# A change to a kernel

A Trainium2 kernel in raw Bass. Each change is traced through the code before it is run; then its result is given, and at the end why.

## The inputs

The reference program's inputs, by name, type and shape:

~~~text
x: float32 [50000, 128]
src: int32 [50000]
dst: int32 [50000]
edge_type_32: int32 [50000]
L0_gnn_Wl: float32 [128, 128]
L0_gnn_Wr: float32 [128, 128]
L0_gnn_att: float32 [4, 32]
L0_gnn_bias_conv: float32 [128]
L0_gnn_gn_weight: float32 [128]
L0_gnn_gn_bias: float32 [128]
L0_gnn_gn_mean_scale: float32 [128]
L1_gnn_basis: float32 [2, 4, 128, 128]
L1_gnn_comp: float32 [2, 32, 4]
L1_gnn_loop_w: float32 [2, 128, 128]
L1_gnn_bias: float32 [2, 128]
~~~

## The kernel

This version passes the check below. Parts that the changes do not touch are left out, as marked.

~~~python
from contextlib import ExitStack
import concourse.bass as bass
from concourse import mybir
F32 = mybir.dt.float32
I32 = mybir.dt.int32
ALU = mybir.AluOpType
ACT = mybir.ActivationFunctionType
AX = mybir.AxisListType
P = 128
D = 128
H = 4
C = D // H
BASES = 4
RELS = 32
LAYERS = 2
N = 50000
E = 50000
NT = 13
GROUP = NT * P
NG = N // GROUP
# ... lines 21 to 40 left out
CHAINS = 4
ROWS = 100
TE = 125
TILES_E = CHAINS * ROWS
GAP = 256
SLOTS = TE + 1
WIDE = D + 2 * H + 1
WIDTHS = (WIDE, D, D)
W_ROWS = N + CHAINS * GAP + P
RING = 6
YBANKS = (1, 2, 3, 4, 7)
QUADS = NODE_TILES // 4 + 1
PAIRS = QUADS // 2
BATCHES = (PAIRS + 1) // 2
def quad_tiles(q):
    return min(4, NODE_TILES - 4 * q)
def tile_rows(b):
    return P if b < NODE_TILES - 1 else TAIL
# ... lines 59 to 66 left out
    def did(self, ins):
        ins.then_inc(self.sem, 1)
        self.n += 1
    def wait(self, upto=None):
        at = self.base + (self.n if upto is None else upto)
        self.eng.wait_ge(self.sem, at if self.turns is None else self.turns * self.per + at)
def in_pairs(eng, pair, rounds, steps=None):
    before = steps.n if steps else 0
# ... lines 75 to 97 left out
def node_rows(dram, i, s, rows, tiles):
    if rows == P:
        part = dram[bass.ds((2 * i + s) * GROUP, GROUP), :]
    else:
        part = dram[NG * GROUP:N, :]
    return part.rearrange("(p t) d -> p (t d)", t=tiles)
def gnn_kernel(nc, x, src, dst, etype, Wl, Wr, att, bias_conv, gn_weight, gn_bias, gn_mean_scale,
               basis, comp, loop_w, bias, out):
    ctx = ExitStack()
    with ctx:
# ... lines 108 to 115 left out
        x1_d = nc.dram_tensor("x1_d", [N, D], F32).ap()
        w_d = [nc.dram_tensor(f"w{l}_d", [W_ROWS, WIDTHS[l]], F32).ap() for l in range(LAYERS + 1)]
# ... lines 118 to 120 left out
        h1_d = nc.dram_tensor("h1_d", [N, D], F32).ap()
# ... lines 122 to 156 left out
        join = sb("join", [1, 8, H])
# ... lines 158 to 166 left out
        tile_base = sb("tile_base", [P, 4])
# ... lines 168 to 172 left out
        end_at = sb("end_at", [1, 1], I32)
        tile_at = sb("tile_at", [P, 4], I32)
        node_at = sb("node_at", [P, 4], I32)
# ... lines 176 to 180 left out
        ident = sb("ident", [P, P])
        ones = sb("ones", [P, P])
# ... lines 183 to 202 left out
        work = [sb(f"work{k}", [P, NT * (D + 2 * H) if k < 14 else 8 * D]) for k in range(16)]
        def tiles_of(k, tiles=NT, width=D):
            return work[k][:, 0:tiles * width].rearrange("p (t d) -> p t d", d=width)
        psum = [ctx.enter_context(nc.psum_tensor(f"bank{k}", [P, 512], F32)) for k in range(8)]
        cleared = sem("cleared")
        tables_in = sem("tables_in")
        weights_in = sem("weights_in")
# ... lines 210 to 214 left out
        stage_done = sem("stage_done")
# ... lines 216 to 231 left out
        zero_ok, zero_out, join_in, join_arg, join_exp, join_ok, join_out = (
            sem("zero_ok"), sem("zero_out"), sem("join_in"), sem("join_arg"), sem("join_exp"), sem("join_ok"), sem("join_out"))
        pair_sel, ag_cp, ag_arg, ag_exp, cv_ok, cv_sq, cv_mm = (
            sem("pair_sel"), sem("ag_cp"), sem("ag_arg"), sem("ag_exp"), sem("cv_ok"), sem("cv_sq"), sem("cv_mm"))
# ... lines 236 to 243 left out
        rowt_out, dlast_out, dlast_in, tile_ok, tile_in = (
            sem("rowt_out"), sem("dlast_out"), sem("dlast_in"), sem("tile_ok"), sem("tile_in"))
        comp_zero, comp_in = sem("comp_zero"), sem("comp_in")
        r = ({n: sem(f"r_{n}") for n in (
# ... lines 248 to 250 left out
            | {n: [sem(f"r_{n}{k}") for k in range(3)] for n in ("h_in", "nh_out")}
            | {n: [sem(f"r_{n}{k}") for k in range(RING)] for n in ("n_in", "nw_in")}
# ... lines 253 to 272 left out
        merged_counts = {n: [v // (1 + stage_of_norm[n]) for v in counts_before(0)[n]] for n in ("n_in", "nh_out")}
        def alone(eng):
            eng.sem_inc(passed, 1)
# ... lines 276 to 281 stand in the diff
        block = ctx.enter_context(nc.Block())
        below, dlast_b = (work[k][:, 0:TILES_E] for k in (2, 3))
        tile_node, fresh, rank = (tile_f[:, k, :, :] for k in range(3))
        dlast = chain_f[0:ROWS, 7, :]
        hot = [quad_of[:, 1024:1536] for quad_of in (work[10], work[12])]
        hot_t = [work[13][:, k * 512:(k + 1) * 512] for k in range(2)]
        node_row = work[13][:, 1024:1536].rearrange("p (g w) -> p g w", g=4)
# ... lines 289 to 291 left out
        def quad(k, s, width=D):
            return work[k][:, s * 4 * width:(s + 1) * 4 * width].rearrange("p (t d) -> p t d", d=width)
        def packed(q, width):
            return quad((5, 0)[q % RING // 3], q % 3, width)
        def h_rows(q):
            return quad((6, 1)[q % RING // 3], q % 3)
# ... lines 298 to 313 left out
        def addresses(eng, row, least=0):
            return nc.values_load_multi_w_load_instructions(
                row, engines=[eng.engine], min_val=least, max_val=N + CHAINS * GAP,
                skip_runtime_bounds_check_because="a rank is below the number of edges, plus a gap for each chain")[1]
        def load_packed(eng, l, q, first, last):
            last = min(last, quad_tiles(q))
            if first < last:
                for t, at in zip(range(first, last), addresses(eng, node_at[q:q + 1, first:last])):
                    eng.dma_start(packed(q, WIDTHS[l + 1])[:, t, :], w_d[l + 1][bass.ds(at, P), :]).then_inc(r["nw_in"][q % RING], 16)
        def wait_packed(eng, l, q):
            before = counts_before(l)["nw_in"][q % RING]
            eng.wait_ge(r["nw_in"][q % RING], before + 64 * (q // RING) + 16 * quad_tiles(q))
        def wait_rows(eng, l, q):
            before = counts_before(l)["n_in"][q % RING]
            eng.wait_ge(r["n_in"][q % RING], before + (32 if l == 1 else 16) * (q // RING + (2 if q == QUADS - 1 else 1)))
        def wait_own(eng, l, q):
            before, turn = counts_before(l)["n_in"][q % RING], q // RING
            eng.wait_ge(r["n_in"][q % RING], before + (32 if l == 1 else 16) * turn + 16 * (2 if q == QUADS - 1 else 1))
# ... lines 332 to 339 left out
        def run_quad(dram, q, tile, load):
            whole = min(4, (N - 4 * q * P) // P)
            pairs = [(tile[:, 0:whole, :], dram[4 * q * P:(4 * q + whole) * P, :].rearrange("(p t) d -> p t d", t=whole))]
            if whole < quad_tiles(q):
                pairs.append((tile[0:TAIL, whole, :], dram[N - TAIL:N, :]))
            return [(a, b) if load else (b, a) for a, b in pairs]
        def run_rows(dram, q, tile, load):
            return (node_quad if q == QUADS - 1 else run_quad)(dram, q, tile, load)
# ... lines 348 to 354 stand in the diff
        @block.sync
        def _(sp):
            def load_tables(src_a, dst_a, etype_a, into):
                for k, a in enumerate((src_a, dst_a, etype_a)):
                    sp.dma_start(raw[:, k, :, :], a.rearrange("(c i p) -> i c p", c=CHAINS, p=TE)).then_inc(into, 16)
                sp.dma_start(before_i[1:ROWS, 0:1], dst_a[TE - 1:TE - 1 + (ROWS - 1) * TE]
                             .rearrange("(i p) -> i p", p=TE)[:, 0:1], allow_slow_non_contiguous=True).then_inc(into, 16)
# ... lines 362 to 367 left out
            sp.dma_start(w_lr[:, 0:D], Wl).then_inc(weights_in, 16)
            sp.dma_start(w_lr[:, D:2 * D], Wr).then_inc(weights_in, 16)
            for tile, row in ((att_b[:, :], att.rearrange("h c -> (h c)")), (conv_b[:, :], bias_conv),
                              (gnw_b[:, :], gn_weight), (gnb_b[:, :], gn_bias), (gms_b[:, :], gn_mean_scale)):
                sp.dma_start(tile, row.partition_broadcast(P)).then_inc(weights_in, 16)
            sp.dma_start(bias_c[:, :], bias.rearrange("l d -> d l"), allow_slow_non_contiguous=True).then_inc(weights_in, 16)
            sp.dma_start(basis_s[:, :, :, :], basis.rearrange("l b k n -> k l b n")).then_inc(weights_in, 16)
            sp.dma_start(loop_s[:, :, :], loop_w.rearrange("l k n -> k l n")).then_inc(weights_in, 16)
# ... lines 376 to 379 left out
            with if_unsorted(sp):
# ... lines 381 to 387 left out
                def show_row(q):
                    after(sp, row_used, q)
                    sp.dma_start(out_idx[:, :], pad_d[bass.ds(q * ET, ET)].partition_broadcast(P)).then_inc(row_in, 16)
# ... lines 391 to 405 left out
            def load(dram, k, into, i, s, rows, tiles):
                sp.dma_start(work[k + s][0:rows, 0:tiles * D], node_rows(dram, i, s, rows, tiles)).then_inc(into[s], 16)
            def save(dram, k, done, i, s, rows, tiles):
                sp.dma_start(node_rows(dram, i, s, rows, tiles), work[k + s][0:rows, 0:tiles * D]).then_inc(done[s], 16)
# ... lines 410 to 420 left out
            def load_own(q):
                if q >= 3:
                    sp.wait_ge(qt_ps, q - 2)
                for to, part in node_quad(x, q, quad(9, q % 3), True):
                    sp.dma_start(to, part).then_inc(q_in[q % 3], 16)
            def save_xl(q):
                sp.wait_ge(ql_cp, q + 1)
                for to, part in node_quad(xl_d, q, quad(11, q % 3), False):
# ... lines 429 to 434 stand in the diff
                    sp.dma_start(w_d[0][bass.ds(at, TE), :], quad(3, i % 3, WIDE)[1:SLOTS, c, :]).then_inc(ew_out[c], 16)
# ... lines 436 to 440 left out
            sp.dma_start(rowt_d[0:TILES_E, :].rearrange("(c i) w -> i c w", c=CHAINS), rowt[:, :, :]).then_inc(rowt_out, 16)
# ... lines 442 to 447 stand in the diff
                if i + 2 < QUADS:
# ... lines 449 to 453 left out
            for c in range(CHAINS):
# ... lines 455 to 464 stand in the diff
                sp.dma_start(head, w_d[0][bass.ds(at, P), :]).then_inc(join_in, 16)
                sp.wait_ge(join_ok, k + 1)
                sp.dma_start(w_d[0][bass.ds(at - GAP, P), :], head).then_inc(join_out, 16)
                sp.wait_ge(join_out, 16 * (k + 1))
            end_stage(sp, 1)
            def load_sums(q):
                if q >= RING:
                    sp.wait_ge(r["m_ps"], q - RING + 1)
                load_packed(sp, -1, q, 0, 3)
            def load_own_rows(q):
                if q // 2 >= 3:
                    sp.wait_ge(cv_ok, q // 2 - 2)
                for to, part in node_quad(xl_d, q, of_pair(own_pair, q), True):
                    sp.dma_start(to, part).then_inc(r["n_in"][q % RING], 16)
            for q in range(QUADS + 8):
                if q < QUADS:
# ... lines 481 to 487 stand in the diff
                for to, part in run_quad(conv_d, q, conv_rows(q), True):
                    sp.dma_start(to, part).then_inc(r["n_in"][q % RING], 16)
                if q >= RING:
# ... lines 491 to 501 stand in the diff
                        if i:
                            sp.wait_ge(r["w_out"][c], was["w_out"][c] + 16 * i)
# ... lines 504 to 513 stand in the diff
                    sp.dma_start(head, w_d[l + 1][bass.ds(at, P), :]).then_inc(r["bridge_in"], 16)
                    sp.wait_ge(r["bridge_ok"], was["bridge_ok"] + k + 1)
                    sp.dma_start(w_d[l + 1][bass.ds(at - GAP, P), :], head).then_inc(r["bridge_out"], 16)
                    sp.wait_ge(r["bridge_out"], was["bridge_out"] + 16 * (k + 1))
                end_stage(sp, 4 + 2 * l)
                def load_group(q):
# ... lines 520 to 527 stand in the diff
                        sp.wait_ge(r["u_ok"], was["u_ok"] + q - RING + 1)
                    for to, part in run_rows(x1_d, q, x_rows(q), True):
                        sp.dma_start(to, part).then_inc(r["n_in"][q % RING], 16)
# ... lines 531 to 537 left out
        def _(pool):
# ... lines 539 to 545 left out
            pool.memset(ones[:, :], 1.0).then_inc(consts, 1)
# ... lines 547 to 560 left out
            pool.sem_inc(consts, 1)
# ... lines 562 to 564 left out
            pool.partition_all_reduce(unsorted[:, 1:2], unsorted[:, 0:1], P, bass.bass_isa.ReduceOp.max).then_inc(order_all, 1)
# ... lines 566 to 582 left out
            for i in range(ROWS):
                if i >= 3:
                    pool.wait_ge(tx_ps, i - 2)
                for c in range(CHAINS):
                    a = c * ROWS + i
                    for k, table in ((0, slot_src), (1, slot_dst)):
                        pool.indirect_dma_start(quad(k, i % 3)[:, c, :], None, x,
                                                bass.IndirectOffsetOnAxis(ap=table[:, a:a + 1], axis=0)).then_inc(e_in[i % 3], 16)
            pool.wait_ge(tile_ok, 1)
            pool.wait_ge(rowt_out, 32)
# ... lines 593 to 599 stand in the diff
                for to, part in node_quad(conv_d, q, of_pair(merged_pair, q), False):
# ... lines 601 to 607 stand in the diff
                if q >= 3:
                    pool.wait_ge(nx_ok, q - 2)
                pool.tensor_scalar(norm[:, k, 1, 0:n], moments[:, k, 0:n, 0], -1.0, None, ALU.mult)
                st.did(pool.tensor_tensor(norm[:, k, 0, 0:n], norm_arg[:, k, 0:n], neg_half[:, 0:n], ALU.pow))
                st.wait()
                pool.tensor_tensor(norm[:, k, 1, 0:n], norm[:, k, 1, 0:n], norm[:, k, 0, 0:n], ALU.mult).then_inc(nx_n, 1)
            def save_nx(q):
                pool.wait_ge(nx_ok, q + 1)
                for to, part in run_quad(x1_d, q, quad(8, q % 3), False):
                    pool.dma_start(to, part).then_inc(r["nh_out"][q % 3], 16)
            for q in range(QUADS + 2):
                if q < QUADS:
                    inverse_row_deviation(q)
                if q >= 2:
# ... lines 622 to 628 stand in the diff
                    if i >= 3:
                        pool.wait_ge(r["t_ps"], was["t_ps"] + i - 2)
                    for c in range(CHAINS):
# ... lines 632 to 638 stand in the diff
                    if q >= 3:
                        pool.wait_ge(r["nh_ok"], was["nh_ok"] + q - 2)
                        pool.wait_ge(r["nd_ok"], was["nd_ok"] + q - 2)
                    pool.tensor_scalar(norm[:, k, 1, 0:n], moments[:, k, 0:n, 0], -1.0, None, ALU.mult)
                    st.did(pool.tensor_tensor(norm[:, k, 0, 0:n], norm_arg[:, k, 0:n], neg_half[:, 0:n], ALU.pow))
                    st.wait()
                    pool.tensor_tensor(norm[:, k, 1, 0:n], norm[:, k, 1, 0:n], norm[:, k, 0, 0:n], ALU.mult).then_inc(r["norm_ok"], 1)
                def save_group(q):
# ... lines 647 to 649 left out
                    for to, part in run_rows((h1_d, out)[l], q, quad(10, q % 3), False):
                        pool.dma_start(to, part).then_inc(r["nh_out"][q % 3], 16)
                lag = (0, 2)[l]
                for q in range(QUADS + lag):
                    if l and q < QUADS:
                        inverse_deviation(q)
                    if q >= lag:
# ... lines 657 to 667 stand in the diff
                for c in range(CHAINS):
                    last = pe.transpose(psum[1 + k][:, c * ROWS:(c + 1) * ROWS], slots[:, k, c, :], ident[0:ROWS, 0:ROWS])
# ... lines 670 to 672 left out
            pe.matmul(psum[0][:, CHAINS:2 * CHAINS], ones[0:ROWS, :], chain_f[0:ROWS, 0, :], start=True, stop=True).then_inc(row_ps, 1)
            pe.wait_ge(slot_ok, 1)
            for k in range(2, 7):
# ... lines 676 to 681 stand in the diff
            def turn_edges(i):
                pe.wait_ge(e_in[i % 3], 128 * (i // 3 + 1))
# ... lines 684 to 687 left out
                for c in range(CHAINS):
                    pe.transpose(A[:, c * P:(c + 1) * P], quad(0, i % 3)[:, c, :], ident[:, :])
# ... lines 690 to 808 left out
            def turn_conv(q):
# ... lines 810 to 812 left out
                for t in range(quad_tiles(q)):
                    rows = tile_rows(4 * q + t)
                    last = pe.transpose(psum[q % 2][:, t * P:t * P + rows], conv_rows(q)[0:rows, t, :], ident[0:rows, 0:rows])
                last.then_inc(nx_t, 1)
            def turn_terms(q):
                to = psum[2 + q % 4]
# ... lines 819 to 821 left out
                for t in range(quad_tiles(q)):
                    rows, at = tile_rows(4 * q + t), slice(t * D, (t + 1) * D)
# ... lines 824 to 832 left out
            for l in range(LAYERS):
                was, width = counts_before(l), D
                per_bank = 4
                def turn(i):
                    pe.wait_ge(r["h_in"][i % 3], was["h_in"][i % 3] + 64 * (i // 3 + 1))
                    if i:
                        pe.wait_ge(r["t_cp"], was["t_cp"] + i)
# ... lines 840 to 842 left out
                def expand(i, c):
                    k = CHAINS * i + c
                    if c == 0:
                        pe.wait_ge(r["t_cp"], was["t_cp"] + i + 1)
# ... lines 847 to 850 left out
                def compact(i):
# ... lines 852 to 856 left out
                    for c in range(CHAINS):
                        o = (c % per_bank) * width
# ... lines 859 to 864 stand in the diff
                    expand(i, 1)
                    if i + 1 < ROWS:
                        turn(i + 1)
                    expand(i, 2)
                    if i >= 2:
                        compact(i - 2)
# ... lines 871 to 895 stand in the diff
                            at = to[:, :].rearrange("d (t p) -> d t p", t=4)[:, :, t * P // 4:(t + 1) * P // 4]
                            last = pe.matmul(at, packed(q, D)[:, t, :], sel.rearrange("r (t p) -> r t p", t=4),
                                             start=False, stop=t == n - 1, skip_group_check=True)
                        else:
                            last = pe.matmul(to[:, t * P:t * P + rows], packed(q, D)[:, t, :], sel[:, 0:rows],
                                             start=False, stop=t == n - 1, skip_group_check=True)
                    last.then_inc(r["m_ps"], 1)
                def turn_back(q):
                    pe.wait_ge(r["th_ok"], was["th_ok"] + q + 1)
                    if q >= 3:
                        pe.wait_ge(r[("nh_ok", "u_ok")[l]], was[("nh_ok", "u_ok")[l]] + q - 2)
                    for t in range(quad_tiles(q)):
# ... lines 908 to 914 stand in the diff
                    if q < QUADS:
# ... lines 916 to 918 left out
                end_stage(pe, 5 + 2 * l)
        @block.scalar
        def _(act):
# ... lines 922 to 1004 left out
            for k in range(CHAINS - 1):
                act.wait_ge(join_arg, k + 1)
                act.activation(join[:, 4:6, :], join[:, 2:4, :], ACT.Exp).then_inc(join_exp, 1)
            end_stage(act, 1)
            def aggregated(q):
                act.wait_ge(r["m_ps"], q + 1)
                if q // 2 >= 4:
                    act.wait_ge(cv_ok, q // 2 - 3)
# ... lines 1013 to 1019 left out
            def share_exps(v):
                n = batch_tiles(v)
                act.wait_ge(ag_arg, v + 1)
                act.activation(shares[:, v % 2, :, 0:n, :], parts[:, v % 2, :, 0:n, :], ACT.Exp).then_inc(ag_exp, 1)
            def squares(q):
                n = quad_tiles(q)
                act.wait_ge(cv_ok, q // 2 + 1)
# ... lines 1027 to 1029 left out
            def last_load(q):
                if q < QUADS:
                    if q >= RING:
                        act.wait_ge(r["m_ps"], q - RING + 1)
# ... lines 1034 to 1036 left out
            for u in range(PAIRS + 4):
# ... lines 1038 to 1044 left out
                    squares(2 * u - 7)
                if u % 2 and u < PAIRS or u == PAIRS - 1:
# ... lines 1047 to 1052 stand in the diff
            act.wait_ge(gc_cp, 1)
            def scaled(q):
# ... lines 1055 to 1058 left out
                act.activation(work[4][:, (q % 3) * 512:(q % 3) * 512 + m], psum[q % 2][:, 0:m], ACT.Identity,
                               bias=gn_cols[:, 1:2], scale=gn_cols[:, 0:1]).then_inc(nx_y, 1)
            def elu_exp(q):
                at = slice((q % 3) * 512, (q % 3) * 512 + quad_columns(q))
                act.wait_ge(nx_m, q + 1)
                act.activation(work[6][:, at], work[5][:, at], ACT.Exp, bias=ones[:, 0:1]).then_inc(nx_e, 1)
            def normalised(q):
# ... lines 1066 to 1068 left out
                for t in range(quad_tiles(q)):
                    rows = tile_rows(4 * q + t)
# ... lines 1071 to 1081 left out
            for l in range(LAYERS):
                was, width = counts_before(l), D
                per_bank = 4
                def turned(i):
# ... lines 1086 to 1088 left out
                    act.activation(quad(1, i % 2), psum[0][:, :].rearrange("p (t d) -> p t d", d=P), ACT.Copy).then_inc(r["t_cp"], 1)
# ... lines 1090 to 1120 left out
                        compacted(i - 2)
                    first_term(i, 3)
# ... lines 1123 to 1135 stand in the diff
                    if q >= 3:
                        act.wait_ge(r["b_ps"], was["b_ps"] + q - 2)
                    act.activation(work[9][:, (q % 3) * 512:(q % 3) * 512 + m], psum[2 + q % 3][:, 0:m], ACT.Tanh,
                                   bias=bias_c[:, l:l + 1]).then_inc(r["th_ok"], 1)
                def normalise(q):
                    k = q % 3
                    act.wait_ge(r["norm_ok"], was["norm_ok"] + q + 1)
                    after(act, r["nh_out"][k], was["nh_out"][k] + 16 * (q // 3))
                    for t in range(2, quad_tiles(q)):
                        rows = tile_rows(4 * q + t)
                        last = act.activation(quad(10, k)[0:rows, t, :], quad(12, k)[0:rows, t, :], ACT.Identity,
                                              bias=norm[0:rows, k, 1, t:t + 1], scale=norm[0:rows, k, 0, t:t + 1])
# ... lines 1148 to 1154 stand in the diff
                    squash(q)
                    if RING <= q + RING - 2 < QUADS:
                        act.wait_ge(r["m_ps"], was["m_ps"] + q - 1)
                    if q + RING - 2 < QUADS:
                        load_packed(act, l, q + RING - 2, 2, 4)
# ... lines 1160 to 1166 left out
        def _(dve):
# ... lines 1168 to 1182 left out
            dve.tensor_reduce(unsorted[0:ROWS, 0:1], backward[:, :, :].rearrange("i c p -> i (c p)"), AX.X, ALU.max).then_inc(order_seen, 1)
            dve.wait_ge(order_all, 1)
            dve.tensor_copy(unsorted_i[:, :], unsorted[:, 1:2]).then_inc(order_known, 1)
            with if_unsorted(dve):
                dst_f, pos, row_f, bound = (work[k][:, 0:ET] for k in range(1, 5))
                shifted = work[5]
                first_id, row_id, part = (fix_s[:, k, 0:1] for k in range(3))
# ... lines 1190 to 1235 left out
            totals, chain_at = chain_f[:, 5, :], chain_f[:, 6, :]
# ... lines 1237 to 1338 left out
            def values(i):
# ... lines 1340 to 1351 left out
                if i:
                    kept = quad(3, (i - 1) % 3, WIDE)[0:1, :, :]
# ... lines 1354 to 1357 left out
                dve.sem_inc(v_ok, 1)
            def hot_types(i):
# ... lines 1360 to 1362 left out
                for k in range(4):
                    last = dve.tensor_tensor(hot[n % 2][:, k * P:(k + 1) * P].rearrange("p (c r) -> p c r", c=CHAINS),
# ... lines 1365 to 1370 stand in the diff
                    maxima(i - 1)
                if 2 <= i <= QUADS + 1:
# ... lines 1373 to 1380 left out
                if i:
                    values(i - 1)
# ... lines 1383 to 1389 stand in the diff
                cont = shared[0:1, c:c + 1]
                of_head = lambda a: a.unsqueeze(1)
                den, top = slice(D, D + H), slice(D + H, D + 2 * H)
                st.did(dve.tensor_scalar(join[:, 0, :], kept[:, 0, top], cont, None, ALU.mult))
                st.did(dve.tensor_scalar(join[:, 6, 0:1], cont, 1.0, LOW, ALU.subtract, ALU.mult))
                st.wait()
                st.did(dve.tensor_scalar(join[:, 0, :], join[:, 0, :], join[:, 6, 0:1], None, ALU.add))
# ... lines 1397 to 1403 left out
                dve.sem_inc(join_arg, 1)
                st.did(dve.tensor_copy(head[:, 0, top], join[:, 1, :]))
                dve.wait_ge(join_exp, k + 1)
                old, new = of_head(join[:, 4, :]), of_head(join[:, 5, :])
                st.did(dve.tensor_tensor(by_head(head[:, :, 0:D]), by_head(head[:, :, 0:D]), per_head(old), ALU.mult))
                st.did(dve.tensor_tensor(head[:, :, den], head[:, :, den], old, ALU.mult))
                st.did(dve.tensor_tensor(by_head(work[4][0:1, 0:D].rearrange("p (t d) -> p t d", t=1)), by_head(kept[:, :, 0:D]),
                                         per_head(new), ALU.mult))
                st.did(dve.tensor_tensor(work[4][0:1, D:D + H], kept[:, 0, den], join[:, 5, :], ALU.mult))
                st.wait()
# ... lines 1414 to 1440 stand in the diff
                was = counts_before(l)
                if q >= 3:
                    dve.wait_ge(r["m_ps"], was["m_ps"] + q - 2)
                order = lane_run if q < QUADS - 1 else lane
                dve.tensor_tensor(quad(8, q % 3)[:, 0:n, :], order[:, :].unsqueeze(1).to_broadcast([P, n, P]),
                                  node_rel[:, 4 * q:4 * q + n].unsqueeze(2).to_broadcast([P, n, P]), ALU.is_equal).then_inc(r["sel_ok"], 1)
            dve.memset(work[12][:, 0:512], 0.0).then_inc(zeroed, 1)
            def pair_matrix(u):
# ... lines 1449 to 1455 left out
                if u >= 2:
                    dve.wait_ge(r["m_ps"], 2 * u - 2)
                dve.tensor_tensor(sel_pair(u), lane[:, :].unsqueeze(1).to_broadcast([P, n, P]),
                                  node_rel[:, 8 * u:8 * u + n].unsqueeze(2).to_broadcast([P, n, P]), ALU.is_equal).then_inc(pair_sel, 1)
# ... lines 1460 to 1559 left out
            def sum_stats(q):
                dve.wait_ge(nx_z, q + 1)
                for t in range(quad_tiles(q)):
                    rows = tile_rows(4 * q + t)
                    last = dve.bn_stats(bn6[0:rows, t, :], psum[2 + q % 4][0:rows, t * D:(t + 1) * D])
                st.did(last)
            def sum_variance(q):
# ... lines 1567 to 1570 left out
                for t in range(n):
                    rows = tile_rows(4 * q + t)
# ... lines 1573 to 1575 left out
                dve.tensor_scalar(norm_arg[:, k, 0:n], moments[:, k, 0:n, 1], EPS, None, ALU.add).then_inc(nx_v, 1)
# ... lines 1577 to 1586 left out
            for l in range(LAYERS):
                was, width = counts_before(l), D
# ... lines 1589 to 1596 left out
                def term(k, b):
# ... lines 1598 to 1603 left out
                    ins = dve.scalar_tensor_tensor(o, psum[YBANKS[k % 5]][:, b * D:(b + 1) * D], coef[:, i, l, c, b:b + 1], o,
                                                   ALU.mult, ALU.add)
                    if b < BASES - 1:
                        st.did(ins)
# ... lines 1608 to 1613 stand in the diff
                            slot_matrix((k + 1) // CHAINS)
                        term(k + 1, 1)
                    if k >= 0:
# ... lines 1617 to 1623 stand in the diff
                    dve.wait_ge(r["bridge_in"], was["bridge_in"] + 16 * (k + 1))
                    dve.scalar_tensor_tensor(head, quad(3, (ROWS - 1) % 3, width)[0:1, c - 1, 0:D], shared[0:1, c:c + 1], head,
                                             ALU.mult, ALU.add).then_inc(r["bridge_ok"], 1)
                end_stage(dve, 4 + 2 * l)
                def rows_back(q):
                    n, k = quad_tiles(q), q % 3
# ... lines 1630 to 1637 left out
                def residual(q):
# ... lines 1639 to 1649 left out
                    dve.tensor_tensor(u[:, 0:whole, :], back[:, 0:whole, :], x_rows(q)[:, 0:whole, :], ALU.add).then_inc(r["u_ok"], 1)
                    dve.wait_ge(r["u_ok"], was["u_ok"] + q + 1)
                    for t in range(n):
                        rows = tile_rows(4 * q + t)
                        last = dve.bn_stats(bn6[0:rows, t, :], u[0:rows, t, :])
                    st.did(last)
                def row_variance(q):
# ... lines 1657 to 1660 left out
                    for t in range(n):
                        rows = tile_rows(4 * q + t)
# ... lines 1663 to 1665 left out
                    dve.tensor_scalar(norm_arg[:, k, 0:n], moments[:, k, 0:n, 1], EPS, None, ALU.add).then_inc(r["var_ok"], 1)
                def normalise_two(q):
                    k = q % 3
                    dve.wait_ge(r["norm_ok"], was["norm_ok"] + q + 1)
                    after(dve, r["nh_out"][k], was["nh_out"][k] + 16 * (q // 3))
                    for t in range(2):
# ... lines 1672 to 1679 stand in the diff
                    if l == 0 and q:
                        rows_back(q - 1)
# ... lines 1682 to 1706 left out
~~~

## The check

Each version is built for the chip and then run in the instruction-level simulator with its race detector on. The run must end, and the outputs must be finite and agree with the reference within bounds. A version can fail by a data race, a semaphore race, a deadlock, NaN or inf, wrong values, a read of memory that it has not written, or a refusal by the build. The simulator fills memory that was never written with NaN and refuses most reads of bytes that still belong to an earlier tile.

## Change 1, to the kernel above

~~~diff
--- before.py
+++ after.py
@@ -276,6 +276,10 @@
         def end_stage(eng, k):
             eng.drain().then_inc(stage_done, 1)
             eng.wait_ge(stage_done, 5 * k)
+        def end_pool_stage(k):
+            pool = nc.gpsimd
+            pool.sem_inc(stage_done, 1)
+            pool.wait_ge(stage_done, 5 * k)
         def if_unsorted(eng):
             eng.wait_ge(order_known, 1)
             return eng.If(eng.value_load(unsorted_i[0:1, 0:1]) > 0)
@@ -348,7 +352,7 @@
         def conv_rows(q):
             return quad((0, 1)[q % RING // 3], q % 3)
         def skip_rows(q):
-            return quad((2, 3)[q % RING // 3], q % 3)
+            return quad((3, 2)[q % RING // 3], q % 3)
         def quad_columns(q):
             return quad_tiles(q) * P - (P - tile_rows(4 * q + quad_tiles(q) - 1))
         edge_rows = lambda a, o=0: a[o:o + FULL_E].rearrange("(p t) -> p t", t=ET)
@@ -429,6 +433,8 @@
                     sp.dma_start(to, part).then_inc(xl_out[q % 3], 16)
             def save_sums(i):
                 sp.wait_ge(ec_cp, i + 1)
+                if i == 0:
+                    sp.wait_ge(zero_out, 16)
                 for c, at in enumerate(addresses(sp, edge_at[i:i + 1, :])):
                     if i:
                         sp.wait_ge(ew_out[c], 16 * i)
@@ -442,6 +448,9 @@
             sp.dma_start(rowt_d[TILES_E:TILES_E + 1, :], far_row[:, :]).then_inc(rowt_out, 16)
             sp.wait_ge(dlast_out, 16)
             sp.dma_start(dlast_b, dlast_d.partition_broadcast(P)).then_inc(dlast_in, 16)
+            sp.wait_ge(zero_ok, 1)
+            end = addresses(sp, end_at[0:1, 0:1])[0]
+            sp.dma_start(w_d[0][bass.ds(end, P), :], work[15][:, 0:WIDE]).then_inc(zero_out, 16)
             for i in range(ROWS + 3):
                 if i + 2 < ROWS:
                     load_drop(i + 2)
@@ -455,10 +464,6 @@
                 sp.wait_ge(ew_out[c], 16 * ROWS)
             for k in range(3):
                 sp.wait_ge(xl_out[k], merged_counts["nh_out"][k])
-            sp.wait_ge(zero_ok, 1)
-            at = addresses(sp, end_at[0:1, 0:1])[0]
-            sp.dma_start(w_d[0][bass.ds(at, P), :], work[6][:, 0:WIDE]).then_inc(zero_out, 16)
-            sp.wait_ge(zero_out, 16)
             for k, c in enumerate(range(CHAINS - 1, 0, -1)):
                 head = work[5][:, 0:WIDE]
                 at = addresses(sp, edge_at[0:1, c:c + 1], GAP)[0]
@@ -481,7 +486,6 @@
                     load_sums(q)
                 if q >= 8:
                     load_own_rows(q - 8)
-            end_stage(sp, 2)
             def load_nx(q):
                 if q >= RING:
                     sp.wait_ge(nx_t, q - RING + 1)
@@ -491,11 +495,26 @@
                     sp.wait_ge(nx_z, q - RING + 1)
                 for to, part in run_quad(x, q, skip_rows(q), True):
                     sp.dma_start(to, part).then_inc(r["n_in"][q % RING], 16)
-            for q in range(QUADS):
+            sp.wait_ge(r["m_ps"], QUADS - 2)
+            sp.wait_ge(cv_ok, PAIRS)
+            for q in range(3):
+                sp.wait_ge(r["nh_out"][q], 16)
+                load_nx(q)
+            end_stage(sp, 2)
+            for q in range(3, QUADS):
                 load_nx(q)
             end_stage(sp, 3)
             for l in range(LAYERS):
                 was, width = counts_before(l), D
+                sp.wait_ge(r["zero_ok"], was["zero_ok"] + 1)
+                end = addresses(sp, end_at[0:1, 0:1])[0]
+                sp.dma_start(w_d[l + 1][bass.ds(end, P), :], work[15][:, 0:width]).then_inc(r["zero_out"], 16)
+                def load_own_rows(q):
+                    for to, part in run_rows((x1_d, h1_d)[l], q, h_rows(q), True):
+                        sp.dma_start(to, part).then_inc(r["n_in"][q % RING], 16)
+                for q in range(3):
+                    load_own_rows(q)
+                sp.wait_ge(r["zero_out"], was["zero_out"] + 16)
                 for i in range(ROWS):
                     sp.wait_ge(r["c_cp"], was["c_cp"] + i + 1)
                     for c, at in enumerate(addresses(sp, edge_at[i:i + 1, :])):
@@ -504,10 +523,6 @@
                         sp.dma_start(w_d[l + 1][bass.ds(at, TE), :], quad(3, i % 3, width)[1:SLOTS, c, :]).then_inc(r["w_out"][c], 16)
                 for c in range(CHAINS):
                     sp.wait_ge(r["w_out"][c], was["w_out"][c] + 16 * ROWS)
-                sp.wait_ge(r["zero_ok"], was["zero_ok"] + 1)
-                at = addresses(sp, end_at[0:1, 0:1])[0]
-                sp.dma_start(w_d[l + 1][bass.ds(at, P), :], work[6][:, 0:width]).then_inc(r["zero_out"], 16)
-                sp.wait_ge(r["zero_out"], was["zero_out"] + 16)
                 for k, c in enumerate(range(CHAINS - 1, 0, -1)):
                     head = work[5][:, 0:width]
                     at = addresses(sp, edge_at[0:1, c:c + 1], GAP)[0]
@@ -520,8 +535,8 @@
                     if q >= RING:
                         sp.wait_ge(r["m_ps"], was["m_ps"] + q - RING + 1)
                     load_packed(sp, l, q, 0, 2)
-                    for to, part in run_rows((x1_d, h1_d)[l], q, h_rows(q), True):
-                        sp.dma_start(to, part).then_inc(r["n_in"][q % RING], 16)
+                    if q >= 3:
+                        load_own_rows(q)
                 def load_skip(q):
                     wait_own(sp, l, q)
                     if q >= RING:
@@ -593,7 +608,7 @@
             for g in range(4):
                 pool.indirect_dma_start(node_row[:, g, :], None, rowt_d,
                                         bass.IndirectOffsetOnAxis(ap=tile_at[:, g:g + 1], axis=0)).then_inc(tile_in, 16)
-            end_stage(pool, 1)
+            end_pool_stage(1)
             for q in range(QUADS):
                 after(pool, r["nh_out"][q % 3], 16 * (q // 3))
                 pool.wait_ge(cv_ok, q // 2 + 1)
@@ -601,7 +616,7 @@
                     pool.dma_start(to, part).then_inc(r["nh_out"][q % 3], 16)
             for k in range(3):
                 pool.wait_ge(r["nh_out"][k], merged_counts["nh_out"][k])
-            end_stage(pool, 2)
+            end_pool_stage(2)
             def inverse_row_deviation(q):
                 n, k = quad_tiles(q), q % 3
                 pool.wait_ge(nx_v, q + 1)
@@ -622,7 +637,7 @@
                     save_nx(q - 2)
             for k in range(3):
                 pool.wait_ge(r["nh_out"][k], counts_before(0)["nh_out"][k])
-            end_stage(pool, 3)
+            end_pool_stage(3)
             for l in range(LAYERS):
                 was = counts_before(l)
                 for i in range(ROWS):
@@ -632,7 +647,7 @@
                         a = c * ROWS + i
                         pool.indirect_dma_start(quad(0, i % 3)[:, c, :], None, (x1_d, h1_d)[l],
                                                 bass.IndirectOffsetOnAxis(ap=slot_src[:, a:a + 1], axis=0)).then_inc(r["h_in"][i % 3], 16)
-                end_stage(pool, 4 + 2 * l)
+                end_pool_stage(4 + 2 * l)
                 def inverse_deviation(q):
                     n, k = quad_tiles(q), q % 3
                     pool.wait_ge(r["var_ok"], was["var_ok"] + q + 1)
@@ -657,11 +672,10 @@
                         save_group(q - lag)
                 for k in range(3):
                     pool.wait_ge(r["nh_out"][k], counts_before(l + 1)["nh_out"][k])
-                end_stage(pool, 5 + 2 * l)
+                end_pool_stage(5 + 2 * l)
         @block.tensor
         def _(pe):
             pe.wait_ge(consts, 12)
-            pe.wait_ge(weights_in, 16 * 10)
             A, B, LEFT, BOTH, SMALL, HOT = (psum[k] for k in (0, 1, 2, 3, 4, 7))
             pe.wait_ge(idx_ok, 1)
             for k in range(2):
@@ -676,6 +690,7 @@
                 for c in range(CHAINS):
                     last = pe.transpose(psum[1 + k][:, c * ROWS:(c + 1) * ROWS], slots[:, k, c, :], ident[0:ROWS, 0:ROWS])
                 last.then_inc(slot_ps, 1)
+            pe.wait_ge(weights_in, 16 * 10)
             pe.wait_ge(pos_ok, 1)
             pe.wait_ge(slot_cp, 5)
             pe.wait_ge(comp_in, 16 * CHAINS * LAYERS)
@@ -859,6 +874,14 @@
                         last = pe.matmul(psum[5 + c // per_bank][0:SLOTS, o:o + width], quad(4, i % 3, SLOTS)[:, c, :],
                                          quad(2, i % 3, width)[:, c, :], start=True, stop=True)
                     last.then_inc(r["c_ps"], 1)
+                def turn_nodes(q):
+                    wait_own(pe, l, q)
+                    if q >= 2:
+                        pe.wait_ge(r["nt_cp"], was["nt_cp"] + q - 1)
+                    for t in range(quad_tiles(q)):
+                        rows = tile_rows(4 * q + t)
+                        last = pe.transpose(psum[q % 2][:, t * P:t * P + rows], h_rows(q)[0:rows, t, :], ident[0:rows, 0:rows])
+                    last.then_inc(r["nt_ps"], 1)
                 turn(0)
                 for i in range(ROWS):
                     expand(i, 0)
@@ -871,25 +894,19 @@
                     expand(i, 3)
                 compact(ROWS - 2)
                 compact(ROWS - 1)
+                pe.wait_ge(r["t_cp"], was["t_cp"] + ROWS)
+                turn_nodes(0)
                 end_stage(pe, 4 + 2 * l)
-                def turn_nodes(q):
-                    wait_own(pe, l, q)
-                    if q >= 2:
-                        pe.wait_ge(r["nt_cp"], was["nt_cp"] + q - 1)
-                    for t in range(quad_tiles(q)):
-                        rows = tile_rows(4 * q + t)
-                        last = pe.transpose(psum[q % 2][:, t * P:t * P + rows], h_rows(q)[0:rows, t, :], ident[0:rows, 0:rows])
-                    last.then_inc(r["nt_ps"], 1)
                 def update(q):
                     n, m = quad_tiles(q), quad_columns(q)
                     to = psum[2 + q % 3]
                     pe.wait_ge(r["nt_cp"], was["nt_cp"] + q + 1)
                     pe.wait_ge(r["sel_ok"], was["sel_ok"] + q + 1)
-                    wait_packed(pe, l, q)
                     if q >= 3:
                         pe.wait_ge(r["th_ok"], was["th_ok"] + q - 2)
                     pe.matmul(to[:, 0:m], loop_s[:, l, :], work[7][:, (q % 2) * 512:(q % 2) * 512 + m],
                               start=True, stop=False, skip_group_check=True)
+                    wait_packed(pe, l, q)
                     for t in range(n):
                         rows, sel = tile_rows(4 * q + t), quad(8, q % 3)[:, t, :]
                         if q < QUADS - 1:
@@ -908,7 +925,6 @@
                         rows = tile_rows(4 * q + t)
                         last = pe.transpose(psum[5 + q % 3][0:rows, t * D:(t + 1) * D], quad(9, q % 3)[:, t, 0:rows], ident[:, :])
                     last.then_inc(r["b_ps"], 1)
-                turn_nodes(0)
                 for q in range(QUADS + 1):
                     if q + 1 < QUADS:
                         turn_nodes(q + 1)
@@ -1047,6 +1063,7 @@
                     share_exps(u // 2)
             act.wait_ge(gn_var, 1)
             act.activation(stat[:, 5, :], stat[:, 4, :], ACT.Sqrt).then_inc(gn_std, 1)
+            act.activation(join[:, 7, :], ones[0:1, 0:H], ACT.Exp)
             end_stage(act, 2)
             act.wait_ge(gc_ps, 1)
             act.activation(gn_cols[:, :], psum[6][:, 0:2 * P].rearrange("p (k d) -> p k d", k=2)[:, :, 0], ACT.Copy).then_inc(gc_cp, 1)
@@ -1123,13 +1140,14 @@
                 for i in (ROWS - 2, ROWS - 1):
                     carry(i)
                     compacted(i)
-                end_stage(act, 4 + 2 * l)
                 def turned_nodes(q):
                     act.wait_ge(r["nt_ps"], was["nt_ps"] + q + 1)
                     if q >= 2:
                         act.wait_ge(r["m_ps"], was["m_ps"] + q - 1)
                     n, m = quad_tiles(q), quad_tiles(q) * P - (P - tile_rows(4 * q + quad_tiles(q) - 1))
                     act.activation(work[7][:, (q % 2) * 512:(q % 2) * 512 + m], psum[q % 2][:, 0:m], ACT.Copy).then_inc(r["nt_cp"], 1)
+                turned_nodes(0)
+                end_stage(act, 4 + 2 * l)
                 def squash(q):
                     m = quad_columns(q)
                     act.wait_ge(r["m_ps"], was["m_ps"] + q + 1)
@@ -1148,7 +1166,6 @@
                     last.then_inc(r["nh_ok"], 1)
                 for q in range(RING - 2):
                     load_packed(act, l, q, 2, 4)
-                turned_nodes(0)
                 for q in range(QUADS):
                     if q + 1 < QUADS:
                         turned_nodes(q + 1)
@@ -1365,6 +1382,7 @@
                                              of_row(slot_etype, i + k).to_broadcast([P, CHAINS, RELS]),
                                              rel_id[:, :].unsqueeze(1).to_broadcast([P, CHAINS, RELS]), ALU.is_equal)
                 last.then_inc(hot_ok, 1)
+            dve.memset(work[15][:, 0:WIDE], 0.0).then_inc(zero_ok, 1)
             for i in range(ROWS + 1):
                 if i:
                     slot_matrix(i - 1)
@@ -1383,7 +1401,27 @@
                 if i % 4 == 0 and i < ROWS:
                     hot_types(i)
             dve.wait_ge(ec_cp, ROWS)
-            dve.memset(work[6][:, 0:WIDE], 0.0).then_inc(zero_ok, 1)
+            dve.wait_ge(tile_in, 16 * 4)
+            less, kept = (work[k][:, 0:512].rearrange("p (g w) -> p g w", g=4)[:, :, 0:TE] for k in (0, 1))
+            node_f = work[7][:, 0:4]
+            st.did(dve.tensor_tensor(less, node_row[:, :, 0:TE], tile_base[:, :].unsqueeze(2).to_broadcast([P, 4, TE]), ALU.is_lt))
+            st.did(dve.tensor_tensor(kept[:, :, 1:TE], node_row[:, :, 1:TE], node_row[:, :, 0:TE - 1], ALU.not_equal))
+            st.did(dve.memset(kept[:, :, 0:1], 1.0))
+            st.wait()
+            st.did(dve.tensor_tensor(less, less, kept, ALU.mult))
+            st.wait()
+            st.did(dve.tensor_reduce(node_f, less, AX.X, ALU.add))
+            st.wait()
+            st.did(dve.tensor_tensor(node_f, node_f, node_row[:, :, TE], ALU.add))
+            st.wait()
+            regions = work[7][:, 4:16].rearrange("p (c g) -> p c g", c=CHAINS - 1)
+            for c in range(1, CHAINS):
+                st.did(dve.tensor_scalar(regions[:, c - 1, :], node_f, chain_at[:, c:c + 1], float(GAP), ALU.is_ge, ALU.mult))
+            st.wait()
+            for c in range(1, CHAINS):
+                to = node_f if c < CHAINS - 1 else node_at[:, :]
+                st.did(dve.tensor_tensor(to, node_f, regions[:, c - 1, :], ALU.add))
+                st.wait()
             for k, c in enumerate(range(CHAINS - 1, 0, -1)):
                 head = work[5][0:1, 0:WIDE].rearrange("p (t d) -> p t d", t=1)
                 kept = quad(3, (ROWS - 1) % 3, WIDE)[0:1, c - 1:c, :]
@@ -1414,27 +1452,6 @@
                 st.did(dve.tensor_tensor(work[5][0:1, 0:D + H], work[5][0:1, 0:D + H], work[4][0:1, 0:D + H], ALU.add))
                 st.wait()
                 dve.sem_inc(join_ok, 1)
-            dve.wait_ge(tile_in, 16 * 4)
-            less, kept = (work[k][:, 0:512].rearrange("p (g w) -> p g w", g=4)[:, :, 0:TE] for k in (0, 1))
-            node_f = work[7][:, 0:4]
-            st.did(dve.tensor_tensor(less, node_row[:, :, 0:TE], tile_base[:, :].unsqueeze(2).to_broadcast([P, 4, TE]), ALU.is_lt))
-            st.did(dve.tensor_tensor(kept[:, :, 1:TE], node_row[:, :, 1:TE], node_row[:, :, 0:TE - 1], ALU.not_equal))
-            st.did(dve.memset(kept[:, :, 0:1], 1.0))
-            st.wait()
-            st.did(dve.tensor_tensor(less, less, kept, ALU.mult))
-            st.wait()
-            st.did(dve.tensor_reduce(node_f, less, AX.X, ALU.add))
-            st.wait()
-            st.did(dve.tensor_tensor(node_f, node_f, node_row[:, :, TE], ALU.add))
-            st.wait()
-            regions = work[7][:, 4:16].rearrange("p (c g) -> p c g", c=CHAINS - 1)
-            for c in range(1, CHAINS):
-                st.did(dve.tensor_scalar(regions[:, c - 1, :], node_f, chain_at[:, c:c + 1], float(GAP), ALU.is_ge, ALU.mult))
-            st.wait()
-            for c in range(1, CHAINS):
-                to = node_f if c < CHAINS - 1 else node_at[:, :]
-                st.did(dve.tensor_tensor(to, node_f, regions[:, c - 1, :], ALU.add))
-                st.wait()
             end_stage(dve, 1)
             def node_matrix(l, q):
                 n = quad_tiles(q)
@@ -1608,6 +1625,7 @@
                         marks[k, b] = st.n
                     else:
                         ins.then_inc(r["y_used"], 1)
+                dve.memset(work[15][:, 0:width], 0.0).then_inc(r["zero_ok"], 1)
                 for k in range(-1, TILES_E):
                     if k + 1 < TILES_E:
                         if (k + 1) % CHAINS == 0:
@@ -1617,7 +1635,8 @@
                         term(k, 3)
                     if k + 1 < TILES_E:
                         term(k + 1, 2)
-                dve.memset(work[6][:, 0:width], 0.0).then_inc(r["zero_ok"], 1)
+                node_matrix(l, 0)
+                node_matrix(l, 1)
                 dve.wait_ge(r["c_cp"], was["c_cp"] + ROWS)
                 for k, c in enumerate(range(CHAINS - 1, 0, -1)):
                     head = work[5][0:1, 0:D]
@@ -1672,8 +1691,6 @@
                         last = dve.tensor_scalar(quad(10, k)[:, t, :], quad(12, k)[:, t, :], norm[:, k, 0, t:t + 1],
                                                  norm[:, k, 1, t:t + 1], ALU.mult, ALU.add)
                     last.then_inc(r["nd_ok"], 1)
-                node_matrix(l, 0)
-                node_matrix(l, 1)
                 for q in range(QUADS + (1, 3)[l]):
                     if q + 2 < QUADS:
                         node_matrix(l, q + 2)
~~~

### Trace

1. Hunks in order.
- `end_pool_stage(k)`: Pool's stage end becomes `sem_inc` plus wait, with no drain.
- `skip_rows`: work[2] and work[3] swap.
- `save_sums(0)` waits `zero_out` 16. The zero DMA to w_d[0] at `end_at` moves ahead of the edge loop and reads work[15].
- Late zero DMA (work[6]) removed.
- `load_nx(0..2)` is issued before `end_stage(sp, 2)`, behind m_ps, cv_ok and nh_out.
- Per layer: zero DMA first, then `load_own_rows(0..2)` into work[6].
- Pool stage ends 1 to 5+2l renamed.
- PE `weights_in` wait later; `turn_nodes(0)` before the barrier; `wait_packed` after the loop matmul.
- Act: extra Exp into join[:,7,:]; `turned_nodes(0)` before the barrier.
- DVE: memsets of work[15] before the edge loops, node_at arithmetic before the joins, `node_matrix(l, 0..1)` before the barrier.

2. Pool without drain. A bare `sem_inc` says nothing about engine completion, as the Trainium skill's PSUM page says of sequencer-only instructions. So what may be in flight?
- Stage 1: gathers into quad(0) are met by PE's `e_in[i % 3], 128 * (i // 3 + 1)`, and node_row by DVE's `tile_in, 16 * 4`.
- Stages 2, 3 and 5: the nh_out waits stand before the increment.
- Norm arithmetic ends in `nx_n` or `norm_ok`, after `st.wait()`; normalising is downstream of those.
- Stage 4: h_in is waited by `turn(i)`.

Each Pool product has its own semaphore. The count is still five increments per stage.

3. Stage 1 zero DMA. DVE increments `zero_ok` with the memset of work[15][:,0:137] (width 1024, fits). SP waits 1, reads end_at and issues. Could DVE's pre-loop path need something SP issues later? SP has already issued dlast_in, and the printed DVE memset sits before `for i in range(ROWS + 1)`. The writer of end_at is on left-out lines. No printed line writes work[15] elsewhere in this stage.

4. Order of writes to w_d[0]. At i = 0 SP waits `zero_out` 16, so every sums DMA follows the zeros; i = 99 is on the same SP stream. Joins follow `ew_out[c], 16 * ROWS`. Previously zeros landed after the sums. Does the last tile now spoil [end, end+128)? It writes 125 rows from `at`, and rows past its used slots come from the compaction matmul with start=True over quad(4) one-hot columns, so they are finite. The last tile starts at or before `end`, so it stops short of end+128 and zeros remain beyond it. Tail rows enter the node sums through `sel`, which compares lane with node_rel; a row that matches no node has weight 0 and only needs to be finite. How node_rel is formed is left out.

5. Join start. SP no longer waits for DVE's late zero_ok before loading work[5]. It waits all ew_out, which needs ec_cp = 100 and hence the last compaction and values(99). xl_out is also waited. For layers, w_out at 16*ROWS needs c_cp and the last term. No DVE edge work is left over work[5]. DVE's join reads remain behind its join_in wait.

6. node_at arithmetic before the joins writes work[0], work[1] and work[7][:,0:16]. Is PE still reading them? `dve.wait_ge(ec_cp, ROWS)` puts the last edge row's transposes and matmuls before it; the node path's DVE part for q = 97 comes at i = 99 in DVE's own loop, before. The join uses work[4], work[5] and join, which are disjoint. node_row is at work[13] columns 1024 to 1535, clear of hot_t. `kept` is rebound inside the join loop, so the name is sound.

7. Early `load_nx`. QUADS = 391//4+1 = 98 and PAIRS = 49. Targets: conv in work[0] slots 0..2, skip in work[3] slots 0..2. Packed quads use work[0] for q%6 of 3..5: the last is q = 95. `m_ps >= 96` covers quads 0..95; 96 and 97 give 96%6 = 0 and 97%6 = 1, which is work[5]. Closed for work[0] against the packed rows.

8. Data of conv_d for q = 0: Pool writes the same 512 rows with one 16-increment DMA on nh_out[0]. The second on that semaphore, q = 3, waits `16 * (q // 3)` = 16 first, so value 16 means quad 0 landed. Same for 1 and 2. n_in additions happen after cv_ok 49, so all stage 2 waits for own rows have been met; the stage 3 totals are unchanged.

9. Who holds work[3] late in stage 2? Act squares, PE cv_mm and Pool saves of the last merged pairs may still run after cv_ok 49. Their buffers (`own_pair`, `merged_pair`, squares) are on left-out lines. The printed stage 2 accesses name work[5], [0] and [12] and no printed line puts them in work[3]. This remains the least provable place.

10. Layer start on SP: zero_ok from DVE's memset, both after the earlier barrier. work[15] was last used in an earlier stage. Zeros go to w_d[l+1], waited before i = 0. `load_own_rows(0..2)` reads x1_d or h1_d, whose saves Pool awaited through nh_out before its stage increment. The target is work[6]; printed edge work uses 0 to 4, and the old zero source there is gone. For q >= 6 the loads keep their m_ps guard. Name reuse is harmless, since stage 2 calls precede it.

11. PE `turn_nodes(0)` writes psum[0]. `t_cp >= was + 100` means Act has read the last turn of that bank; compaction uses 5, expansion 1 to 4 and 7. `wait_own(pe, l, 0)` asks base+16, which SP issued before its edge loop. Act copies into work[7][:,0:512] after compacted(99), then drains. No cycle: PE needs only Act's t_cp and SP's early DMA, and Act needs nt_ps.

12. `update`: the start=True matmul reads loop_s and work[7] behind nt_cp; packed is first read after `wait_packed`, ahead of the start=False matmuls. The bank's previous reader is covered by th_ok. PE's weights_in wait still precedes weight uses, since the transposes shown need only slots and ident; ten DMAs make 160.

13. DVE node_matrix(l, 0) and (l, 1) write quad(8, 0) and (8, 1). Stage 3's saves of work[8] were awaited, and for l = 1 the previous stage's matmuls are behind the barrier. sel_ok still counts one per q, because the loop begins at q + 2.

14. Act's Exp: join is [1, 8, H], so index 7 exists; ones[0:1, 0:4] matches [1, 4]. Stage 1 join work is behind DVE's drain. Legal and unused.

15. Weighing: printed lines show every moved access with a closing wait. The riskiest is the early skip-row load into work[3]; `sp.wait_ge(cv_ok, PAIRS)` with `m_ps` at QUADS - 2 is the line that must close it, and hidden buffer placement is the residue. The change is expected to pass.

Verdict before the run: it passes the check (chance of passing: 77 in 100).

### Result

The version passed the check. It also gave the right result on a Trainium2 chip.

## Why change 1 passed

A near version failed with a semaphore race:

~~~text
SemaphoreRace: SP (I-6632) increments semaphore 240:r_n_in2 from 256 to 272 and is not ordered after DVE (I-62720)'s wait for it >= 256, which can be met by SP (I-6611) (incremented it to 256) and also by this update: on hardware the wait may pass after either.
~~~

From that version to this one:

~~~diff
--- before.py
+++ after.py
@@ -497,5 +497,5 @@
                     sp.dma_start(to, part).then_inc(r["n_in"][q % RING], 16)
             sp.wait_ge(r["m_ps"], QUADS - 2)
-            sp.wait_ge(cv_ok, PAIRS - 3)
+            sp.wait_ge(cv_ok, PAIRS)
             for q in range(3):
                 sp.wait_ge(r["nh_out"][q], 16)
~~~

The easiest place to break is the early `load_nx(q)` for q 0 to 2, issued before `end_stage(sp, 2)`. It increments the same `r["n_in"][q % RING]` that the own-row loads of that stage used. `sp.wait_ge(cv_ok, PAIRS)` keeps it right.

Own-row quads on index 2 are 2, 8, up to 92: sixteen quads, 256 in all. Quad 92 belongs to pair 46. With 49 pairs, `sp.wait_ge(cv_ok, PAIRS - 3)` asks for 46, so pairs 0 to 45 are finished and pair 46 may still be waiting. The message shows just that: SP raises `r_n_in2` from 256 to 272, not ordered after DVE's wait for at least 256. That wait is likely pair 46's own-row wait; the message gives no source line. The full count, 49, orders that wait first.

The deciding rule is the message's: a wait must not be meetable by either of two increments when the one it did not count is ordered neither after the wait nor after the increments it counted. The Trainium skill's DMA page warns likewise that a later DMA's early increments can fill a shared semaphore's count.

The trace in hindsight. The forecast was right. Step 8 decided it: "n_in additions happen after cv_ok 49, so all stage 2 waits for own rows have been met". That rests on left-out DVE lines between the own-row wait and the `cv_ok` increment; the near run's message supports it. Step 15 put the greatest risk in the bytes of work[3], while the near version broke on the semaphore count of the same loads. Steps 3, 4 and 9 rested partly on left-out lines: the writer of `end_at`, `node_rel`, and the stage 2 buffers. The pass, in the simulator and on the chip, shows no fault from the early zero rows, the missing Pool drain or the early loads into work[3].

To carry over. When loads move ahead of a stage barrier and reuse the earlier stage's DMA semaphore, compute the last value awaited on each index and which work unit awaits it. Then check that the guard's count covers that unit, or that the moved loads are ordered after the increments that its wait counts, apart from whether the buffer is free.
